# Two-layer decoder: attention, quantized FFN, linear attention, and routed experts

A Trainium2 kernel in raw Bass, and a series of changes to it. Each change is traced through the code, then its result is given.

The kernel runs 2048 tokens of width 128 as four chunks of 512, two chunks per pass, so `PASSES` is 2. Each of the two streams has its own SBUF buffers and four of the eight PSUM banks. Every compute engine holds a generator per stream for the whole network, and `weave` interleaves the two into one instruction queue inside a `Fori`. TensorE projects, transposes and scores, ScalarE evacuates and spreads, VectorE does rotations, softmax steps and norms, and Pool does the reciprocal square roots of the token norms and adds biases into `resid`. Counting semaphores order all accesses across engines, and the sync engine loads, stores, and clears the per-pass semaphores between passes.

## The inputs

The reference program's inputs, by name, type and shape:

~~~text
x: float32 [32, 64, 128]
ctx_1024: float32 [32, 64, 128]
L0_attn_Wq: float32 [128, 128]
L0_attn_Wk: float32 [128, 128]
L0_attn_Wv: float32 [128, 128]
L0_attn_Wo: float32 [128, 128]
L0_xattn_Wq: float32 [128, 128]
L0_xattn_Wk: float32 [128, 128]
L0_xattn_Wv: float32 [128, 128]
L0_xattn_Wp: float32 [128, 128]
L0_xattn_bp: float32 [128]
L0_xattn_ln_g: float32 [8]
L0_xattn_ln_b: float32 [8]
L0_ffn_w_gate: float32 [352, 128]
L0_ffn_w_up: float32 [352, 128]
L0_ffn_w_down: float32 [128, 352]
L1_attn_cpe1_w: float32 [128, 1, 3]
L1_attn_cpe1_b: float32 [128]
L1_attn_norm1_g: float32 [128]
L1_attn_norm1_b: float32 [128]
L1_attn_in_w: float32 [128, 128]
L1_attn_in_b: float32 [128]
L1_attn_actp_w: float32 [128, 128]
L1_attn_actp_b: float32 [128]
L1_attn_dwc_w: float32 [128, 1, 3]
L1_attn_dwc_b: float32 [128]
L1_attn_qk_w: float32 [128, 256]
L1_attn_qk_b: float32 [256]
L1_attn_lepe_w: float32 [128, 1, 3]
L1_attn_lepe_b: float32 [128]
L1_attn_out_w: float32 [128, 128]
L1_attn_out_b: float32 [128]
L1_attn_cpe2_w: float32 [128, 1, 3]
L1_attn_cpe2_b: float32 [128]
L1_attn_norm2_g: float32 [128]
L1_attn_norm2_b: float32 [128]
L1_attn_fc1_w: float32 [128, 512]
L1_attn_fc1_b: float32 [512]
L1_attn_fc2_w: float32 [512, 128]
L1_attn_fc2_b: float32 [128]
L1_xattn_Wq: float32 [128, 128]
L1_xattn_bq: float32 [128]
L1_xattn_Wk: float32 [128, 128]
L1_xattn_bk: float32 [128]
L1_xattn_Wv: float32 [128, 128]
L1_xattn_bv: float32 [128]
L1_xattn_Wo: float32 [128, 128]
L1_xattn_bo: float32 [128]
L1_ffn_W_router: float32 [128, 8]
L1_ffn_W_gate: float32 [8, 128, 256]
L1_ffn_b_gate: float32 [8, 256]
L1_ffn_W_up: float32 [8, 128, 256]
L1_ffn_b_up: float32 [8, 256]
L1_ffn_W_out: float32 [8, 256, 128]
L1_ffn_b_out: float32 [8, 128]
~~~

## The kernel

This version passes the check below. Parts that the changes do not touch are left out, as marked.

~~~python
from contextlib import ExitStack
import numpy as np
import concourse.bass as bass
from concourse import mybir
F32 = mybir.dt.float32
BF16 = mybir.dt.bfloat16
I32 = mybir.dt.int32
U32 = mybir.dt.uint32
ALU = mybir.AluOpType
ACT = mybir.ActivationFunctionType
AX = mybir.AxisListType.X
B, S, D = 32, 64, 128
H, DK = 16, 8
P = 128
TILES = 4
TOK = TILES * P
SEQ = TOK // S
XBANK = -(-SEQ * 128 // 512)
CHUNKS = B * S // TOK
STREAMS = 2
PASSES = CHUNKS // STREAMS
GROUPS, GH = 4, 4
PAIRS = H // 2
EPS = 1e-5
FFN, FFN_PAD, BLOCK = 352, 384, 16
KC = FFN_PAD // P
HID = 512
EXPERTS, EM = 8, 256
ABOVE_TIE = float(np.float32(1.0 - 2.0 ** -23))
MAGIC = 1.5 * 2.0 ** 22
COLS = ["x_ln_g", "x_ln_b", "cpe1_b", "n1_g", "n1_b", "in_b", "actp_b", "dwc_b", "q_b", "k_b", "lepe_b",
        "out_b", "cpe2_b", "n2_g", "n2_b", "fc2_b", "bq", "bk", "bv",
        "cpe1_w0", "cpe1_w1", "cpe1_w2", "dwc_w0", "dwc_w1", "dwc_w2", "lepe_w0", "lepe_w1", "lepe_w2",
        "cpe2_w0", "cpe2_w1", "cpe2_w2"]
COL = {n: k for k, n in enumerate(COLS)}
MATS = ["a0_q", "a0_qs", "a0_k", "a0_ks", "a0_v", "a0_o", "a1_q", "a1_k", "a1_v", "a1_o",
        "in", "actp", "q", "k", "out", "a2_q", "a2_k", "a2_v", "a2_o"]
MAT = {n: k for k, n in enumerate(MATS)}
TABLES = [("ident", P), ("rope", P), ("diag", P), ("cos_q", S), ("sin_q", S), ("cos_k", S), ("sin_k", S),
          ("head", H), ("member", GH), ("iota", EXPERTS)]
TAB, _w = {}, 0
for _n, _c in TABLES:
    TAB[_n] = (_w, _w + _c)
    _w += _c
TABLE_W = _w
WINDOW = 12
HEADS_NORM = 17
LATE = 11
def steps(*names):
    return {n: k + 1 for k, n in enumerate(names)}
BLOCK_PE = steps("n_turned 1", "n_back 1", "in_proj 1", "act_proj 1", "lk_proj 1", "lq_proj 1", "v_turned 1",
                 "roped 1", "roped 2", "kv_sum 1", "l_den 1", "l_num 1", "att_turned 1", "out_proj 1",
                 "n_turned 2", "n_back 2", "fc1_done 1", "fc1_done 2", "fc1_done 3", "fc1_done 4", "fc2_done 1")
BLOCK_ACT = steps("conv_mid 1", "n_here 1", "y_here 1", "conv_mid 2", "act_here 1", "xi_here 1",
                  "elu_parts 1", "elu_parts 2", "vz_here 1", "conv_mid 3", "rope_here 1", "rope_here 2",
                  "conv_mid 4", "n_here 2", "gelu_here 1", "gelu_here 2", "gelu_here 3", "gelu_here 4")
BLOCK_DVE = steps("conv_left 1", "conv_done 1", "n_stat 1", "n_mean 1", "n_done 1", "conv_left 2", "conv_done 2",
# ... lines 58 to 60 left out
BLOCK_POOL = steps("n_eps 1", "n_rstd 1", "n_eps 2", "n_rstd 2")
ORDER = {
# ... lines 63 to 86 left out
def spans_of(numbers):
    spans = []
    for n in sorted(numbers):
        if spans and spans[-1].stop == n:
            spans[-1] = range(spans[-1].start, n + 1)
        else:
            spans.append(range(n, n + 1))
    return spans
def weave(first, second, order):
    turns = (first, second)
    for k, count in enumerate(order):
        for _ in range(count):
            next(turns[k % 2], None)
    for t in turns:
        at_once(t)
def at_once(program):
    for _ in program:
        pass
class Stream:
    pass
def decoder(nc, x_in, ctx_in, mats_in, cols_in, fp4_gu_in, fp4_d_in, fc1_in, fc1b_in, fc2_in, bp_in, bo_in,
            router_in, wg_in, wu_in, eb_in, wo_in, bout_in, tables_in, cmask_in, identb_in, out):
    with ExitStack() as ctx:
        def sb(name, shape, dt=F32):
            return ctx.enter_context(nc.sbuf_tensor(name, shape, dt))
        def sem(name):
            return ctx.enter_context(nc.semaphore(name))
        cleared = []
        def placed(t, at, *shape):
            size = int(np.prod(shape))
            letters = "abc"[:len(t.shape) - 1]
            flat = t[(slice(None),) * len(t.shape)].rearrange(f"p {' '.join(letters)} -> p ({' '.join(letters)})")
            assert at + size <= flat.shape[1]
            names = "uvw"[:len(shape)]
            return flat[:, at:at + size].rearrange(f"p ({' '.join(names)}) -> p {' '.join(names)}",
                                                   **dict(zip(names, shape)))
        def signal(name):
            s = sem(name)
            cleared.append(s)
            return s
# ... lines 127 to 147 left out
        ps = ctx.enter_context(nc.psum_tensor("ps", [P, 8, 512], F32))
        def stream(k):
            name = f"s{k}_"
            h = Stream()
            h.ps = ps[:, 4 * k:4 * k + 4, :]
            h.xin = sb(name + "xin", [P, TILES, P])
            h.cin = sb(name + "cin", [P, TILES, P])
            h.x = sb(name + "x", [P, TILES, P])
            h.xT = sb(name + "xT", [P, TOK])
            h.cT = sb(name + "cT", [P, TOK])
            h.resid = sb(name + "resid", [P, TILES, P])
            h.qT = sb(name + "qT", [P, TOK])
            h.kT = sb(name + "kT", [P, TOK])
            h.q4 = sb(name + "q4", [P, GROUPS, TOK])
            h.k4 = sb(name + "k4", [P, SEQ, GH, S])
            h.v2_all = sb(name + "v2", [P, SEQ * H + WINDOW - 2, DK + 1])
            h.v2 = h.v2_all[:, 0:SEQ * H, :].rearrange("p (b h) e -> p b h e", h=H)
            h.probs = sb(name + "probs", [P, 2, H, S])
            h.pT = sb(name + "pT", [P, 2, PAIRS, P])
            h.row_max = sb(name + "row_max", [P, 2, H])
            h.rden = sb(name + "rden", [P, 2, H])
            h.heads = sb(name + "heads", [P, 2, P])
            h.headsT = sb(name + "headsT", [P, 2, P])
            h.r = sb(name + "r", [P, 2, P])
            h.st = sb(name + "st", [P, 2, 6])
            h.mv = sb(name + "mv", [P, 2, 2])
# ... lines 174 to 236 left out
            h.pT_here = signal(name + "pT_here")
            h.mixed = signal(name + "mixed")
            h.den_here = signal(name + "den_here")
            h.heads_here = signal(name + "heads_here")
            h.heads_turned = signal(name + "heads_turned")
            h.headsT_here = signal(name + "headsT_here")
            h.projected = signal(name + "projected")
            h.ct_turned = signal(name + "ct_turned")
            h.ct_here = signal(name + "ct_here")
            h.rot = signal(name + "rot")
            h.hln = signal(name + "hln")
            h.squared = signal(name + "squared")
            h.qk_turned = signal(name + "qk_turned")
            h.fq = signal(name + "fq")
            h.ffn_x = signal(name + "ffn_x")
            h.gated = signal(name + "gated")
            h.silu_here = signal(name + "silu_here")
            h.hidden = signal(name + "hidden")
            h.hq_here = signal(name + "hq_here")
            h.hq_turned = signal(name + "hq_turned")
            h.hT_here = signal(name + "hT_here")
            h.logits = signal(name + "logits")
            h.rt = signal(name + "rt")
            h.r_exp = signal(name + "r_exp")
            h.ew_here = signal(name + "ew_here")
# ... lines 262 to 277 left out
        QW = 2 * KC * P
# ... lines 279 to 281 left out
        def col(name):
            return cols[:, COL[name]:COL[name] + 1]
        def mat(name):
            return mats[:, MAT[name], :]
        def tab(name):
            a, b = TAB[name]
            return tabs[:, a:b]
        def seqs(t):
            return t.rearrange("p (b n) -> p b n", n=S)
        def tile(t):
            return slice(P * t, P * t + P)
# ... lines 293 to 296 left out
        fp4_here = sem("fp4_here")
        late_here = sem("late_here")
        last_stored = sem("last_stored")
        zeros_set = sem("zeros_set")
        v_ones_set = sem("v_ones_set")
        conv_mids_set = sem("conv_mids_set")
        v_zeros_set = sem("v_zeros_set")
        consts_set = sem("consts_set")
        once = sem("once")
        fp4_w_ready = sem("fp4_w_ready")
        fp4_w_turned = sem("fp4_w_turned")
        fp4_w_here = sem("fp4_w_here")
        ENGINES = ("pe", "act", "dve", "pool")
        through = {e: signal("through_" + e) for e in ENGINES}
        opened = {e: sem("opened_" + e) for e in ENGINES}
        spans = spans_of([s.num for s in cleared])
        block = ctx.enter_context(nc.Block())
        @block.sync
        def _(sp):
            def tiles(dram, c, k):
                return dram.rearrange("(c k t p) d -> c k p t d", k=STREAMS, t=TILES, p=P)[c, k]
            def load(c, k):
                sp.dma_start(streams[k].cin[:, :, :], tiles(ctx_in, c, k)).then_inc(streams[k].c_here, 16)
                sp.dma_start(streams[k].xin[:, :, :], tiles(x_in, c, k)).then_inc(streams[k].x_here, 16)
            def prefetch(c):
                for k, h in enumerate(streams):
                    sp.wait_ge(h.summed, TILES)
                    sp.sem_clear(h.c_here)
                    sp.sem_clear(h.x_here)
                    load(c, k)
            def close_pass():
                for t in through.values():
                    sp.wait_ge(t, 1)
                for span in spans:
                    sp.sem_clear(span)
            def open_pass():
                for t in opened.values():
                    sp.sem_inc(t, 1)
# ... lines 335 to 337 left out
            sp.dma_start(fp4_d, fp4_d_in).then_inc(fp4_here, 16)
            sp.dma_start(identb[:, :], identb_in).then_inc(tabs_here, 16)
            for k in range(STREAMS):
                load(0, k)
            sp.dma_start(mats[:, :, :], mats_in).then_inc(mats_here, 16)
            sp.dma_start(cmask[:, :], cmask_in).then_inc(mask_here, 16)
            late = ((bp[:, :], bp_in.partition_broadcast(P)), (bo[:, :], bo_in.partition_broadcast(P)),
                    (fc1[:, :], fc1_in), (fc1b[:, :], fc1b_in), (fc2[:, :, :], fc2_in),
# ... lines 346 to 359 left out
            for k, h in enumerate(streams):
                sp.wait_ge(h.x_new, 6 * TILES)
                sp.wait_ge(h.stored, 16)
                sp.dma_start(tiles(out, PASSES - 1, k), h.x[:, :, :]).then_inc(last_stored, 16)
            sp.wait_ge(last_stored, 16 * STREAMS)
        @block.tensor
        def _(pe):
            def turn_x(h, sub, src, bank):
                yield
                for t in range(TILES):
                    if sub:
                        pe.wait_ge(h.x_new, (sub - 1) * TILES + t + 1)
                    ins = pe.transpose(h.ps[:, bank, tile(t)], src[:, t, :], ident)
                ins.then_inc(h.xt_turned, 1)
            def values(h, src, w, bank):
                for b in range(SEQ):
                    for half in range(2):
                        ins = pe.matmul(h.ps[S * half:S * half + S, bank + b // 4, tile(b % 4)],
                                        src[:, S * b:S * b + S], mat(w), start=True, stop=True)
                ins.then_inc(h.v_proj, 1)
            def attention_tiles(h, n, sub, causal, w_out, tail={}):
                base = n * TILES
                def turn_probs(t, part):
                    yield
                    pe.wait_ge(h.exped, base + t + 1)
                    if n or t or part:
                        pe.wait_ge(h.pT_here, 2 * (base + t) + part)
                    for j in range(4):
                        ins = pe.transpose(h.ps[:, 2, tile(j)],
                                           h.probs[:, t % 2, 8 * part + 2 * j:8 * part + 2 * j + 2, :]
                                           .rearrange("p h k -> p (h k)"), ident)
                    ins.then_inc(h.p_turned, 1)
                def score(t, part):
                    bank = part
                    if causal:
                        pe.matmul(h.ps[:, bank, :].rearrange("p (h k) -> p h k", k=S), identb[:, :],
                                  cmask[:, :].rearrange("p (o k) -> p o k", o=1).to_broadcast([P, 8, S]),
                                  start=True, stop=False, skip_group_check=True)
                    for g in (2 * part, 2 * part + 1):
                        for b in range(2):
                            sq = 2 * t + b
                            ins = pe.matmul(h.ps[S * b:S * b + S, bank, 256 * (g % 2):256 * (g % 2) + 256],
                                            h.q4[:, g, S * sq:S * sq + S],
                                            h.k4[:, sq, :, :].rearrange("p m k -> p (m k)"),
                                            start=not causal, stop=True, skip_group_check=True)
                    return ins
                for u in range(TILES + 5):
                    if 0 <= u - 4 < TILES:
                        yield
                        pe.wait_ge(h.headsT_here, base + u - 3)
                        if u - 3 < TILES:
                            pe.wait_ge(h.heads_here, base + u - 2)
                        pe.matmul(h.ps[:, 3, P:2 * P], h.headsT[:, u % 2, :], mat(w_out),
                                  start=True, stop=True).then_inc(h.projected, 1)
                    if 0 <= u - 1 < TILES:
                        yield from turn_probs(u - 1, 0)
                    if u < TILES:
                        if u == 0:
                            pe.wait_ge(h.q4_here, n + 1)
                            pe.wait_ge(h.k4_here, n + 1)
                            pe.wait_ge(h.v2_here, n + 1)
                        else:
                            yield
                            pe.wait_ge(h.shifted, base + u)
                        score(u, 0)
                    if 0 <= u - 3 < TILES:
                        yield
                        pe.wait_ge(h.heads_here, base + u - 2)
                        if u - 3 >= 1:
                            pe.wait_ge(h.summed, sub * TILES + u - 3)
                        pe.transpose(h.ps[:, 3, 0:P], h.heads[:, (u - 3) % 2, :], ident).then_inc(h.heads_turned, 1)
                    if u < TILES:
                        score(u, 1).then_inc(h.scores, 1)
                    if 0 <= u - 1 < TILES:
                        yield from turn_probs(u - 1, 1)
                    if 0 <= u - 2 < TILES:
                        t = u - 2
                        yield
                        pe.wait_ge(h.pT_here, 2 * (base + t) + 2)
                        if u - 3 >= 0:
                            pe.wait_ge(h.headsT_here, base + u - 2)
                        if u - 4 >= 0:
                            pe.wait_ge(h.summed, sub * TILES + u - 3)
                        for j in range(PAIRS):
                            for b in range(2):
# ... lines 445 to 452 left out
            def project_tokens(h, j, src, w, sig):
                for t in range(TILES):
                    ins = pe.matmul(h.ps[:, j, tile(t)], src[:, tile(t)], mat(w), start=True, stop=True)
                ins.then_inc(sig, 1)
            def keys_ahead(h):
                yield
                pe.wait_ge(h.shifted, TILES)
                project_tokens(h, 1, h.cT, "a1_k", h.k_proj)
            def turn_heads(h, j):
                yield
                pe.wait_ge(h.hln, HEADS_NORM * (2 - j))
                for t in range(TILES):
                    ins = pe.transpose(h.ps[:, j, tile(t)], h.qk[j][:, H * t:H * t + H, :].rearrange("p h d -> p (h d)"),
                                       ident)
                ins.then_inc(h.qk_turned, 1)
            def self_attention(h):
# ... lines 469 to 479 left out
                pe.matmul(h.ps[:, 0, 0:TOK], mat("a0_q"), h.xT[:, :], start=True, stop=True)
                pe.matmul(h.ps[:, 1, 0:TOK], mat("a0_qs"), h.xT[:, :], start=True, stop=True).then_inc(h.q_proj, 1)
                pe.matmul(h.ps[:, 2, 0:TOK], mat("a0_k"), h.xT[:, :], start=True, stop=True)
                pe.matmul(h.ps[:, 3, 0:TOK], mat("a0_ks"), h.xT[:, :], start=True, stop=True).then_inc(h.k_proj, 1)
                yield
                pe.wait_ge(h.q_here, 1)
                values(h, h.xT, "a0_v", 0)
                yield
                pe.wait_ge(h.k_here, 1)
                pe.wait_ge(zeros_set, STREAMS)
                pe.wait_ge(v_ones_set, 1)
                yield from attention_tiles(h, 0, 0, True, "a0_o", {1: keys_ahead})
                yield from turn_heads(h, 1)
            def cross_attention(h):
                yield from turn_x(h, 1, h.x, 2)
                yield
                pe.wait_ge(h.xt_here, 2)
                project_tokens(h, 0, h.xT, "a1_q", h.q_proj)
                values(h, h.cT, "a1_v", 2)
                yield from turn_heads(h, 0)
                yield from attention_tiles(h, 1, 1, False, "a1_o")
            def ffn(h):
# ... lines 502 to 506 left out
                for u in range(TILES + 3):
# ... lines 508 to 527 left out
                    if 0 <= u - 1 < TILES:
# ... lines 529 to 535 left out
                        ins.then_inc(h.hq_turned, 1)
            def turn_tokens(h, src, bank):
                for t in range(TILES):
                    ins = pe.transpose(h.ps[:, bank, tile(t)], src[:, tile(t)], ident)
                return ins
            def turn_back(h, n, bank):
                yield
                pe.wait_ge(h.block_dve, BLOCK_DVE[f"n_done {n + 1}"])
                for t in range(TILES):
                    ins = pe.transpose(h.ps[:, bank, tile(t)], h.nt[:, t, :], ident)
                ins.then_inc(h.block_pe, 1)
            def linear_block(h):
# ... lines 548 to 553 left out
                pe.wait_ge(h.block_act, BLOCK_ACT["n_here 1"])
                pe.matmul(h.ps[:, 3, 0:TOK], mat("in"), h.xn[:, :], start=True, stop=True).then_inc(h.block_pe, 1)
                pe.matmul(h.ps[:, 0, 0:TOK], mat("actp"), h.xn[:, :], start=True, stop=True).then_inc(h.block_pe, 1)
                yield
                pe.wait_ge(h.block_act, BLOCK_ACT["xi_here 1"])
                pe.matmul(h.ps[:, 1, 0:TOK], mat("k"), h.xi[:, :], start=True, stop=True).then_inc(h.block_pe, 1)
                pe.matmul(h.ps[:, 2, 0:TOK], mat("q"), h.xi[:, :], start=True, stop=True).then_inc(h.block_pe, 1)
                turn_tokens(h, h.xi, 3).then_inc(h.block_pe, 1)
                yield
# ... lines 563 to 567 left out
                pe.wait_ge(h.block_dve, BLOCK_DVE["lqk_here 2"])
                pe.matmul(h.ps[:, 1, 0:TOK], tab("rope"), h.l_q[:, :], start=True, stop=True).then_inc(h.block_pe, 1)
                yield
                pe.wait_ge(h.block_act, BLOCK_ACT["rope_here 1"])
# ... lines 572 to 595 left out
                pe.wait_ge(h.block_dve, BLOCK_DVE["mix_here 2"])
                pe.matmul(h.ps[:, 3, 0:TOK], mat("out"), h.y0[:, :], start=True, stop=True).then_inc(h.block_pe, 1)
                pe.matmul(h.ps[:, 1, 0:TOK], mat("a2_k"), h.cT[:, :], start=True, stop=True).then_inc(h.k_proj, 1)
                yield
                pe.wait_ge(h.block_dve, BLOCK_DVE["x2_here 1"])
# ... lines 601 to 610 left out
                def fc1_part(m):
                    yield
                    if m >= 2:
                        pe.wait_ge(h.block_act, BLOCK_ACT[f"gelu_here {m - 1}"])
                    pe.matmul(h.ps[:, 2 + m % 2, 0:TOK], fc1[:, tile(m)], h.xn[:, :], start=True, stop=True).then_inc(h.block_pe, 1)
                def fc2_part(m):
                    yield
                    pe.wait_ge(h.block_act, BLOCK_ACT[f"gelu_here {m + 1}"])
                    return pe.matmul(h.ps[:, 0, 0:TOK], fc2[:, m, :], h.gel[:, m, :], start=m == 0, stop=m == HID // P - 1)
# ... lines 620 to 633 left out
            def causal_cross_attention(h):
                yield from turn_x(h, 4, h.x, 3)
                yield
                pe.wait_ge(h.xt_here, 5)
                pe.matmul(h.ps[:, 0, 0:TOK], mat("a2_q"), h.xT[:, :], start=True, stop=True).then_inc(h.q_proj, 1)
                yield from attention_tiles(h, 2, 4, True, "a2_o")
            def experts(h):
# ... lines 641 to 680 left out
            def network(h):
                yield from self_attention(h)
                yield from cross_attention(h)
                yield from ffn(h)
                yield from linear_block(h)
                yield from causal_cross_attention(h)
                yield from experts(h)
# ... lines 688 to 703 left out
        def _(act):
            def take_x(h, n, bank):
                yield
                act.wait_ge(h.xt_turned, n)
                act.activation(h.xT[:, :], h.ps[:, bank, 0:TOK], ACT.Copy).then_inc(h.xt_here, 1)
            def take_values(h, n, bank):
                yield
                act.wait_ge(h.v_proj, n + 1)
                act.wait_ge(v_ones_set, 1)
                for half in range(2):
                    rows = slice(S * half, S * half + S)
                    for q in range(XBANK):
                        ins = act.activation(
                            h.v2[rows, 4 * q:4 * q + 4, half::2, 0:DK],
                            h.ps[rows, bank + q, :].rearrange("p (b j s d) -> p b j s d", b=4, s=2, d=DK)[:, :, :, half, :],
                            ACT.Copy)
                ins.then_inc(h.v2_here, 1)
            def spread_queries(h, n):
                yield
                act.wait_ge(h.q_here, n + 1)
                act.wait_ge(zeros_set, STREAMS)
                for g in range(GROUPS):
                    rows = slice(32 * g, 32 * g + 32)
                    ins = act.activation(h.q4[rows, g, :], h.qT[rows, :], ACT.Copy)
                ins.then_inc(h.q4_here, 1)
            def spread_keys(h, n):
                yield
                act.wait_ge(h.k_here, n + 1)
                for m in range(GH):
                    ins = act.activation(h.k4[:, :, m, :], seqs(h.kT[:, :]), ACT.Copy, scale=tab("member")[:, m:m + 1])
                ins.then_inc(h.k4_here, 1)
            def square_heads(h, j):
                yield
                act.wait_ge(h.hln, HEADS_NORM * (1 - j) + 3)
                act.activation(h.qk2[j], h.qk[j], ACT.Square).then_inc(h.squared, 1)
            def gain_heads(h, j, dst, sig):
                yield
                act.wait_ge(h.qk_turned, 2 - j)
                act.activation(dst[:, :], h.ps[:, j, 0:TOK], ACT.Identity, scale=col("x_ln_g"), bias=col("x_ln_b")).then_inc(sig, 1)
            def attention_tiles(h, n, bias=None, tail={}):
                base = n * TILES
                def take_probs(t, part):
                    yield
                    act.wait_ge(h.p_turned, 2 * (base + t) + part + 1)
                    if t >= 2:
                        act.wait_ge(h.mixed, base + t - 1)
                    act.activation(h.pT[:, t % 2, 4 * part:4 * part + 4, :].rearrange("p j q -> p (j q)"), h.ps[:, 2, :],
                                   ACT.Copy).then_inc(h.pT_here, 1)
                for u in range(TILES + 5):
                    if 0 <= u - 1 < TILES:
# ... lines 754 to 771 left out
            def self_attention(h):
                yield
                act.wait_ge(h.ct_turned, 1)
                act.activation(h.cT[:, :], h.ps[:, 0, 0:TOK], ACT.Copy).then_inc(h.ct_here, 1)
                yield from take_x(h, 1, 3)
                yield from spread_queries(h, 0)
# ... lines 778 to 782 left out
            def cross_attention(h):
                yield from take_x(h, 2, 2)
                yield from take_values(h, 1, 2)
                yield from square_heads(h, 0)
                yield from gain_heads(h, 0, h.qT, h.q_here)
                yield from spread_queries(h, 1)
                yield from attention_tiles(h, 1)
            def ffn(h):
                yield from take_x(h, 3, 3)
                for u in range(TILES + 3):
# ... lines 793 to 798 left out
                    if 0 <= u - 1 < TILES:
# ... lines 800 to 802 left out
                        if t >= 2:
                            act.wait_ge(h.projected, 2 * TILES + t - 1)
                        act.activation(h.hT[:, t % 2, :], h.ps[:, 2, 0:FFN_PAD], ACT.Copy).then_inc(h.hT_here, 1)
            def linear_block(h):
                yield
                act.wait_ge(h.xt_turned, 4)
                act.wait_ge(conv_mids_set, 1)
                act.activation(h.a0[:, :], h.ps[:, 0, 0:TOK], ACT.Identity, scale=cw1[:, 0:1], bias=col("cpe1_b")).then_inc(h.block_act, 1)
                act.activation(h.xT[:, :], h.ps[:, 0, 0:TOK], ACT.Copy).then_inc(h.xt_here, 1)
                yield
                act.wait_ge(h.block_pe, BLOCK_PE["n_back 1"])
                act.activation(h.xn[:, :], h.ps[:, 2, 0:TOK], ACT.Identity, scale=col("n1_g"), bias=col("n1_b")).then_inc(h.block_act, 1)
                yield
                act.wait_ge(h.block_pe, BLOCK_PE["in_proj 1"])
                act.activation(h.y0[:, :], h.ps[:, 3, 0:TOK], ACT.Identity, bias=col("in_b")).then_inc(h.block_act, 1)
                yield
                act.wait_ge(h.block_act, BLOCK_ACT["y_here 1"])
                act.activation(h.y1[:, :], h.y0[:, :], ACT.Identity, scale=col("dwc_w1"), bias=col("dwc_b")).then_inc(h.block_act, 1)
                yield
                act.wait_ge(h.block_pe, BLOCK_PE["act_proj 1"])
# ... lines 823 to 826 left out
                for which, bank, bias, dst, e in (("lk_proj 1", 1, "k_b", h.l_k, h.e_k), ("lq_proj 1", 2, "q_b", h.l_q, h.e_q)):
                    yield
                    act.wait_ge(h.block_pe, BLOCK_PE[which])
                    act.activation(dst[:, :], h.ps[:, bank, 0:TOK], ACT.Relu, bias=col(bias))
                    act.activation(e[:, :], h.ps[:, bank, 0:TOK], ACT.Exp, bias=col(bias)).then_inc(h.block_act, 1)
                yield
                act.wait_ge(h.block_pe, BLOCK_PE["v_turned 1"])
# ... lines 834 to 838 left out
                act.wait_ge(h.block_act, BLOCK_ACT["xi_here 1"])
                act.activation(h.lep[:, :], h.xi[:, :], ACT.Identity, scale=col("lepe_w1"), bias=col("lepe_b")).then_inc(h.block_act, 1)
                yield
                act.wait_ge(h.block_pe, BLOCK_PE["roped 1"])
                act.activation(h.k_rope[:, :, :].rearrange("p t e -> p (t e)"), h.ps[:, 0, 0:TOK], ACT.Copy).then_inc(h.block_act, 1)
                yield
                act.wait_ge(h.block_pe, BLOCK_PE["roped 2"])
                act.activation(h.q_rope[:, :], h.ps[:, 1, 0:TOK], ACT.Copy).then_inc(h.block_act, 1)
                yield
                act.wait_ge(h.block_dve, BLOCK_DVE["x2_here 1"])
                act.activation(h.a0[:, :], h.a1[:, :], ACT.Identity, scale=cw1[:, 1:2], bias=col("cpe2_b")).then_inc(h.block_act, 1)
                yield from take_values(h, 2, 2)
                yield
                act.wait_ge(h.block_pe, BLOCK_PE["n_back 2"])
                act.activation(h.xn[:, :], h.ps[:, 1, 0:TOK], ACT.Identity, scale=col("n2_g"), bias=col("n2_b")).then_inc(h.block_act, 1)
                for m in range(HID // P):
                    yield
# ... lines 856 to 858 left out
            def causal_cross_attention(h):
                yield from take_x(h, 5, 3)
                yield from spread_queries(h, 2)
                yield from attention_tiles(h, 2, col("bv"))
            def experts(h):
# ... lines 864 to 867 left out
                for n in range(2 * EXPERTS):
# ... lines 869 to 873 left out
                    if n == 1:
                        yield
                        act.wait_ge(h.ew_turned, 1)
                        act.activation(h.ewT[:, :], h.ps[0:EXPERTS, 3, 0:TOK], ACT.Copy).then_inc(h.ewT_here, 1)
            def network(h):
                yield from self_attention(h)
                yield from cross_attention(h)
                yield from ffn(h)
                yield from linear_block(h)
                yield from causal_cross_attention(h)
                yield from experts(h)
# ... lines 885 to 888 left out
            act.activation(d_w[:, :, :], ps[:, 2, 0:KC * P].rearrange("p (c n) -> p c n", n=P),
                           ACT.Copy).then_inc(fp4_w_here, 1)
            act.wait_ge(late_here, 16 * LATE)
            with act.Fori(0, PASSES):
# ... lines 893 to 897 left out
        def _(dve):
# ... lines 899 to 903 left out
                def over(t):
                    return t.rearrange("p (b o) -> p b o", o=1).to_broadcast([P, blocks, BLOCK])
# ... lines 906 to 942 left out
            def norm_x(h, sub, t, src=None):
                yield
                dve.wait_ge(h.rstd_here, sub * TILES + t + 1)
                dve.tensor_scalar(h.x[:, t, :], h.r[:, t % 2, :] if src is None else src,
                                  h.mv[:, t % 2, 0:1], h.rs[:, t % 2:t % 2 + 1], ALU.subtract, ALU.mult).then_inc(h.x_new, 1)
# ... lines 948 to 997 left out
            def self_attention(h):
                yield from rotated(h, 0, h.q_proj, h.qT, h.q_here, 0, "q")
                yield from rotated(h, 1, h.k_proj, h.kT, h.k_here, 2, "k")
                dve.wait_ge(h.stored, 16)
                centre, invert, scale = heads_norm(h, 1)
                yield from attention_tiles(h, 0, 0, h.xin, {1: centre, 2: invert, 3: scale})
            def heads_norm(h, j):
                c = HEADS_NORM * (1 - j)
                G = TILES * H
                src = h.ps[:, j, 0:TOK].rearrange("p (h d) -> p h d", d=DK)
                def over(t):
                    return t.rearrange("p (h o) -> p h o", o=1).to_broadcast([P, G, DK])
# ... lines 1010 to 1048 left out
                def scale(h):
                    yield from newton(c + 13)
                    yield
                    dve.wait_ge(h.hln, c + 16)
                    dve.tensor_tensor(h.qk[j], h.qk[j], over(h.qky), ALU.mult).then_inc(h.hln, 1)
                return centre, invert, scale
            def cross_attention(h):
                for part in heads_norm(h, 0):
                    yield from part(h)
                yield from attention_tiles(h, 1, 1, h.resid, {2: lambda h: quantize_x(h, 0)})
# ... lines 1059 to 1095 left out
            def ffn_weights(h):
                gu3 = fp4_gu.rearrange("p c (b k) -> p (c b) k", k=BLOCK)
                ins = yield from quantize(h, gu3, gu3, 2 * KC * P // BLOCK, once, 0)
                ins.then_inc(once, 1)
                dve.wait_ge(once, 9)
                d3 = fp4_d.rearrange("p (b k) -> p b k", k=BLOCK)
                ins = yield from quantize(h, d3, d3, FFN_PAD // BLOCK, once, 9)
                ins.then_inc(fp4_w_ready, 1)
                dve.wait_ge(fp4_w_ready, 1)
            def taps(h, n, dst, src, w):
                yield
                dve.wait_ge(h.block_act, BLOCK_ACT[f"conv_mid {n + 1}"])
                dve.scalar_tensor_tensor(seqs(dst)[:, :, 1:S], seqs(src)[:, :, 0:S - 1], col(w + "_w0"),
                                         seqs(dst)[:, :, 1:S], ALU.mult, ALU.add).then_inc(h.block_dve, 1)
                yield
                dve.wait_ge(h.block_dve, BLOCK_DVE[f"conv_left {n + 1}"])
                dve.scalar_tensor_tensor(seqs(dst)[:, :, 0:S - 1], seqs(src)[:, :, 1:S], col(w + "_w2"),
                                         seqs(dst)[:, :, 0:S - 1], ALU.mult, ALU.add).then_inc(h.block_dve, 1)
# ... lines 1114 to 1198 left out
            def causal_cross_attention(h):
                yield
                dve.wait_ge(h.q_proj, 3)
                dve.tensor_scalar(h.qT[:, :], h.ps[:, 0, 0:TOK], col("bq"), float(DK) ** -0.5, ALU.add, ALU.mult).then_inc(h.q_here, 1)
                yield from attention_tiles(h, 2, 4, h.resid)
            def experts(h):
                count = [0]
                def step(ins):
                    count[0] += 1
                    ins.then_inc(h.rt, 1)
                    yield
                    dve.wait_ge(h.rt, count[0])
                def over(t):
                    return t.to_broadcast([P, TILES, EXPERTS])
                def flat(k):
                    return h.small[:, :, k:k + 1].rearrange("p t o -> p (t o)")
# ... lines 1215 to 1249 left out
                def add_expert(e):
                    yield
                    dve.wait_ge(h.e_out, e + 1)
                    for t in range(TILES):
                        dve.wait_ge(h.e_acc, TILES * e + t + 1)
                        dve.scalar_tensor_tensor(h.acc[:, t, :], h.ps[:, 2, tile(t)], h.ew[:, t, e:e + 1], h.acc[:, t, :],
                                                 ALU.mult, ALU.add).then_inc(h.e_acc, 1)
# ... lines 1257 to 1275 left out
                for u in range(TILES + 1):
                    if u < TILES:
                        n = 5 * TILES + u + 1
                        yield
                        dve.wait_ge(h.e_acc, TILES * EXPERTS + u + 1)
                        dve.wait_ge(h.x_new, n - 2)
                        dve.bn_stats(h.st[:, u % 2, :], h.acc[:, u, :]).then_inc(h.stat, 1)
# ... lines 1283 to 1287 left out
            def network(h):
                yield from self_attention(h)
                yield from cross_attention(h)
                yield from ffn(h)
                yield from linear_block(h)
                yield from causal_cross_attention(h)
                yield from experts(h)
# ... lines 1295 to 1303 left out
            dve.tensor_scalar(cw1[:, 0:1], col("cpe1_w1"), 1.0, None, ALU.add)
            dve.tensor_scalar(cw1[:, 1:2], col("cpe2_w1"), 1.0, None, ALU.add).then_inc(conv_mids_set, 1)
            dve.wait_ge(fp4_here, 32)
            at_once(ffn_weights(streams[0]))
# ... lines 1308 to 1314 left out
        def _(pool):
            def rstd(h, sub, t):
                n = sub * TILES + t + 1
                yield
                pool.wait_ge(h.mean_here, n)
                pool.tensor_tensor(h.rs[:, t % 2:t % 2 + 1], h.mv[:, t % 2, 1:2], eps[:, 0:1], ALU.add).then_inc(h.eps_added, 1)
                yield
                pool.wait_ge(h.eps_added, n)
                pool.tensor_tensor(h.rs[:, t % 2:t % 2 + 1], h.rs[:, t % 2:t % 2 + 1], minus_half[:, 0:1],
                                   ALU.pow).then_inc(h.rstd_here, 1)
            def block_rstd(h, n):
                yield
                pool.wait_ge(h.block_dve, BLOCK_DVE[f"n_mean {n + 1}"])
                pool.tensor_tensor(h.nrs[:, :].rearrange("p (t o) -> p t o", o=1), h.nmv[:, :, 1:2],
                                   eps[:, :].rearrange("p (t o) -> p t o", o=1), ALU.add).then_inc(h.block_pool, 1)
                yield
                pool.wait_ge(h.block_pool, BLOCK_POOL[f"n_eps {n + 1}"])
                pool.tensor_tensor(h.nrs[:, :], h.nrs[:, :], minus_half[:, :], ALU.pow).then_inc(h.block_pool, 1)
            def residual(h, sub, bias):
                yield
                for t in range(TILES):
                    pool.wait_ge(h.x_new, (sub - 1) * TILES + t + 1)
                pool.tensor_tensor(h.resid[:, :, :], h.x[:, :, :],
                                   bias[:, :].rearrange("p (o d) -> p o d", o=1).to_broadcast([P, TILES, P]),
                                   ALU.add).then_inc(h.resid_here, 1)
            def norms(h, sub):
                for t in range(TILES):
                    yield from rstd(h, sub, t)
            def network(h):
                yield from norms(h, 0)
                yield from residual(h, 1, bp)
                yield from norms(h, 1)
                yield from norms(h, 2)
                yield from block_rstd(h, 0)
                yield from block_rstd(h, 1)
                yield from norms(h, 3)
                yield from residual(h, 4, bo)
                yield from norms(h, 4)
                yield from norms(h, 5)
            pool.memset(minus_half[:, :], -0.5).then_inc(consts_set, 1)
            pool.memset(eps[:, :], EPS).then_inc(consts_set, 1)
            for h in streams:
                pool.memset(h.q4[:, :, :], 0.0)
                pool.memset(h.vz[:, :, :, :], 0.0).then_inc(zeros_set, 1)
            pool.wait_ge(consts_set, 2)
            pool.wait_ge(late_here, 16 * LATE)
            with pool.Fori(0, PASSES):
                pool.wait_ge(opened["pool"], 1)
                pool.sem_clear(opened["pool"])
                weave(network(streams[0]), network(streams[1]), ORDER["pool"])
                pool.drain().then_inc(through["pool"], 1)
def _tables():
    c = np.arange(P)
    t = {"ident": np.eye(P)}
    theta = 1.0 / 10000.0 ** (np.arange(P // 2) / (P // 2))
    rope = np.zeros((P, P))
    k = np.arange(P // 2)
    rope[2 * k, 2 * k], rope[2 * k + 1, 2 * k] = np.cos(theta), -np.sin(theta)
    rope[2 * k, 2 * k + 1], rope[2 * k + 1, 2 * k + 1] = np.sin(theta), np.cos(theta)
    t["rope"] = rope
    t["diag"] = c[:, None] // DK == c[None, :] // DK
    angle = np.arange(S)[None, :] * (10000.0 ** (-(c % DK // 2) * (2.0 / DK)))[:, None]
    sign = np.where(c % 2 == 0, -1.0, 1.0)[:, None]
    t["cos_k"], t["sin_k"] = np.cos(angle), sign * np.sin(angle)
    t["cos_q"], t["sin_q"] = t["cos_k"] / np.sqrt(DK), t["sin_k"] / np.sqrt(DK)
    t["head"] = c[:, None] // DK == np.arange(H)[None, :]
    t["member"] = c[:, None] // DK % GH == np.arange(GH)[None, :]
    t["iota"] = np.broadcast_to(np.arange(EXPERTS), (P, EXPERTS))
    q = c % S
    causal = np.where(np.arange(S)[None, :] <= q[:, None], 0.0, -1e30)
    return np.concatenate([t[n].astype(np.float32) for n, _ in TABLES], axis=1), causal, np.eye(P)
def kernel(**inputs):
    import concourse.bacc as bacc
    from concourse.bass_utils import run_bass_kernel_spmd
    a = {k: np.asarray(v) for k, v in inputs.items()}
    l0, l1 = "L0_attn_", "L1_attn_"
    swap = np.arange(P) ^ 1
    mats = {"a0_q": a[l0 + "Wq"].T, "a0_qs": a[l0 + "Wq"][swap].T, "a0_k": a[l0 + "Wk"].T, "a0_ks": a[l0 + "Wk"][swap].T,
            "a0_v": a[l0 + "Wv"].T, "a0_o": a[l0 + "Wo"].T,
            "a1_q": a["L0_xattn_Wq"].T, "a1_k": a["L0_xattn_Wk"].T, "a1_v": a["L0_xattn_Wv"].T, "a1_o": a["L0_xattn_Wp"].T,
            "in": a[l1 + "in_w"], "actp": a[l1 + "actp_w"], "q": a[l1 + "qk_w"][:, 0:P], "k": a[l1 + "qk_w"][:, P:],
            "out": a[l1 + "out_w"],
            "a2_q": a["L1_xattn_Wq"].T, "a2_k": a["L1_xattn_Wk"].T, "a2_v": a["L1_xattn_Wv"].T, "a2_o": a["L1_xattn_Wo"].T}
    col = {"x_ln_g": np.tile(a["L0_xattn_ln_g"], H), "x_ln_b": np.tile(a["L0_xattn_ln_b"], H),
           "n1_g": a[l1 + "norm1_g"], "n1_b": a[l1 + "norm1_b"], "n2_g": a[l1 + "norm2_g"], "n2_b": a[l1 + "norm2_b"],
           "q_b": a[l1 + "qk_b"][0:P], "k_b": a[l1 + "qk_b"][P:],
           "bq": a["L1_xattn_bq"], "bk": a["L1_xattn_bk"], "bv": a["L1_xattn_bv"]}
    for n in ("cpe1", "dwc", "lepe", "cpe2", "in", "actp", "out", "fc2"):
        col[n + "_b"] = a[f"{l1}{n}_b"]
    for n in ("cpe1", "dwc", "lepe", "cpe2"):
        for k in range(3):
            col[f"{n}_w{k}"] = a[f"{l1}{n}_w"][:, 0, k]
    def rows(w, chunks):
        return w.reshape(chunks, P, -1).transpose(1, 0, 2)
    pad = ((0, FFN_PAD - FFN), (0, 0))
# ... lines 1410 to 1427 left out
    for name, v in arrays.items():
        v = np.ascontiguousarray(v)
        feed["in_" + name] = v
        aps.append(nc.dram_tensor("in_" + name, v.shape, mybir.dt.from_np(v.dtype), kind="ExternalInput").ap())
    out = nc.dram_tensor("out_x", (B * S, D), F32, kind="ExternalOutput").ap()
# ... lines 1433 to 1436 left out
~~~

## The check

Each version is built for the chip and then run in the instruction-level simulator with its race detector on. The run must end, and the outputs must be finite and agree with the reference within bounds. A version can fail by a data race (a PSUM bank conflict among them), a semaphore race, a deadlock, NaN or inf, wrong values, a read of memory that it has not written, or a refusal by the build. The simulator fills memory that was never written with NaN and refuses most reads of bytes that still belong to an earlier tile.

## Change 1, to the kernel above

~~~diff
--- before.py
+++ after.py
@@ -1373,6 +1373,7 @@
     rope[2 * k, 2 * k + 1], rope[2 * k + 1, 2 * k + 1] = np.sin(theta), np.cos(theta)
     t["rope"] = rope
     t["diag"] = c[:, None] // DK == c[None, :] // DK
+    t["centre"] = t["ident"] - t["diag"] / DK
     angle = np.arange(S)[None, :] * (10000.0 ** (-(c % DK // 2) * (2.0 / DK)))[:, None]
     sign = np.where(c % 2 == 0, -1.0, 1.0)[:, None]
     t["cos_k"], t["sin_k"] = np.cos(angle), sign * np.sin(angle)
@@ -1391,7 +1392,7 @@
     swap = np.arange(P) ^ 1
     mats = {"a0_q": a[l0 + "Wq"].T, "a0_qs": a[l0 + "Wq"][swap].T, "a0_k": a[l0 + "Wk"].T, "a0_ks": a[l0 + "Wk"][swap].T,
             "a0_v": a[l0 + "Wv"].T, "a0_o": a[l0 + "Wo"].T,
-            "a1_q": a["L0_xattn_Wq"].T, "a1_k": a["L0_xattn_Wk"].T, "a1_v": a["L0_xattn_Wv"].T, "a1_o": a["L0_xattn_Wp"].T,
+            "a1_q": a["L0_xattn_Wq"], "a1_k": a["L0_xattn_Wk"], "a1_v": a["L0_xattn_Wv"].T, "a1_o": a["L0_xattn_Wp"].T,
             "in": a[l1 + "in_w"], "actp": a[l1 + "actp_w"], "q": a[l1 + "qk_w"][:, 0:P], "k": a[l1 + "qk_w"][:, P:],
             "out": a[l1 + "out_w"],
             "a2_q": a["L1_xattn_Wq"].T, "a2_k": a["L1_xattn_Wk"].T, "a2_v": a["L1_xattn_Wv"].T, "a2_o": a["L1_xattn_Wo"].T}
~~~

The change adds a `"centre"` entry to the dictionary in `_tables` and passes `L0_xattn_Wq` and `L0_xattn_Wk` as `a1_q` and `a1_k` without the transpose. Two things are to be checked: whether the packed tables still match the `TAB` offsets built from `TABLES`, and whether `a1_q` and `a1_k` have the orientation that `project_tokens` needs as its moving operand.

`_tables` ends with `np.concatenate([t[n].astype(np.float32) for n, _ in TABLES], axis=1)`, and `TAB` is filled from that same list. `TABLES` has ten names and `"centre"` is not among them. The new 128 by 128 array is made on the host and never packed, so the table width and every offset hold.

`project_tokens` calls `pe.matmul(h.ps[:, j, tile(t)], src[:, tile(t)], mat(w), start=True, stop=True)`. The Trainium skill's TensorE page gives a matmul as `lhsT.T @ rhs`, so element (token, e) is the sum over d of src[d, token] times mat[d, e]. The rows of the matrix must be input features. `values` puts `"a1_v"` in the same operand place, and that one is packed as `a["L0_xattn_Wv"].T`.

With `a["L0_xattn_Wq"]` and `a["L0_xattn_Wk"]` packed raw, the rows are output features, and PE computes x @ W where x @ W.T is meant. Both shapes are 128 by 128, so nothing refuses it. Queries and keys of all 512 tokens of every chunk are finite but wrong, the cross-attention weights follow them, and the error travels through every later layer into `out`.

Verdict: it gives wrong values.

Result: the version gave wrong values.

~~~text
output 0 (32, 64, 128): relative error 1.135e+00 (under 2e-2 is asked for); farthest at (16, 24, 87): -4.059621334075928 for 1.6459449529647827
~~~

## Change 2, to the kernel above

~~~diff
--- before.py
+++ after.py
@@ -37,7 +37,7 @@
         "in", "actp", "q", "k", "out", "a2_q", "a2_k", "a2_v", "a2_o"]
 MAT = {n: k for k, n in enumerate(MATS)}
 TABLES = [("ident", P), ("rope", P), ("diag", P), ("cos_q", S), ("sin_q", S), ("cos_k", S), ("sin_k", S),
-          ("head", H), ("member", GH), ("iota", EXPERTS)]
+          ("head", H), ("member", GH), ("side", 2), ("iota", EXPERTS)]
 TAB, _w = {}, 0
 for _n, _c in TABLES:
     TAB[_n] = (_w, _w + _c)
@@ -158,7 +158,7 @@
             h.resid = sb(name + "resid", [P, TILES, P])
             h.qT = sb(name + "qT", [P, TOK])
             h.kT = sb(name + "kT", [P, TOK])
-            h.q4 = sb(name + "q4", [P, GROUPS, TOK])
+            h.q4 = sb(name + "q4", [P, 2, TOK])
             h.k4 = sb(name + "k4", [P, SEQ, GH, S])
             h.v2_all = sb(name + "v2", [P, SEQ * H + WINDOW - 2, DK + 1])
             h.v2 = h.v2_all[:, 0:SEQ * H, :].rearrange("p (b h) e -> p b h e", h=H)
@@ -389,18 +389,21 @@
                                            h.probs[:, t % 2, 8 * part + 2 * j:8 * part + 2 * j + 2, :]
                                            .rearrange("p h k -> p (h k)"), ident)
                     ins.then_inc(h.p_turned, 1)
-                def score(t, part):
-                    bank = part
+                def score(t):
+                    quarters = [(half, b) for half in range(2) for b in range(2)]
                     if causal:
-                        pe.matmul(h.ps[:, bank, :].rearrange("p (h k) -> p h k", k=S), identb[:, :],
-                                  cmask[:, :].rearrange("p (o k) -> p o k", o=1).to_broadcast([P, 8, S]),
-                                  start=True, stop=False, skip_group_check=True)
-                    for g in (2 * part, 2 * part + 1):
-                        for b in range(2):
+                        for half, b in quarters:
+                            rows = slice(S * half, S * half + S)
+                            pe.matmul(h.ps[S * b:S * b + S, half, :].rearrange("p (h k) -> p h k", k=S), identb[rows, rows],
+                                      cmask[rows, :].rearrange("p (o k) -> p o k", o=1).to_broadcast([S, 8, S]),
+                                      start=True, stop=False, skip_group_check=True)
+                    for side in range(2):
+                        for half, b in quarters:
                             sq = 2 * t + b
-                            ins = pe.matmul(h.ps[S * b:S * b + S, bank, 256 * (g % 2):256 * (g % 2) + 256],
-                                            h.q4[:, g, S * sq:S * sq + S],
-                                            h.k4[:, sq, :, :].rearrange("p m k -> p (m k)"),
+                            rows = slice(S * half, S * half + S)
+                            ins = pe.matmul(h.ps[S * b:S * b + S, half, 256 * side:256 * side + 256],
+                                            h.q4[rows, side, S * sq:S * sq + S],
+                                            h.k4[rows, sq, :, :].rearrange("p m k -> p (m k)"),
                                             start=not causal, stop=True, skip_group_check=True)
                     return ins
                 for u in range(TILES + 5):
@@ -421,15 +424,13 @@
                         else:
                             yield
                             pe.wait_ge(h.shifted, base + u)
-                        score(u, 0)
+                        score(u).then_inc(h.scores, 1)
                     if 0 <= u - 3 < TILES:
                         yield
                         pe.wait_ge(h.heads_here, base + u - 2)
                         if u - 3 >= 1:
                             pe.wait_ge(h.summed, sub * TILES + u - 3)
                         pe.transpose(h.ps[:, 3, 0:P], h.heads[:, (u - 3) % 2, :], ident).then_inc(h.heads_turned, 1)
-                    if u < TILES:
-                        score(u, 1).then_inc(h.scores, 1)
                     if 0 <= u - 1 < TILES:
                         yield from turn_probs(u - 1, 1)
                     if 0 <= u - 2 < TILES:
@@ -721,10 +722,8 @@
             def spread_queries(h, n):
                 yield
                 act.wait_ge(h.q_here, n + 1)
-                act.wait_ge(zeros_set, STREAMS)
-                for g in range(GROUPS):
-                    rows = slice(32 * g, 32 * g + 32)
-                    ins = act.activation(h.q4[rows, g, :], h.qT[rows, :], ACT.Copy)
+                for side in range(2):
+                    ins = act.activation(h.q4[:, side, :], h.qT[:, :], ACT.Copy, scale=tab("side")[:, side:side + 1])
                 ins.then_inc(h.q4_here, 1)
             def spread_keys(h, n):
                 yield
@@ -1354,7 +1353,6 @@
             pool.memset(minus_half[:, :], -0.5).then_inc(consts_set, 1)
             pool.memset(eps[:, :], EPS).then_inc(consts_set, 1)
             for h in streams:
-                pool.memset(h.q4[:, :, :], 0.0)
                 pool.memset(h.vz[:, :, :, :], 0.0).then_inc(zeros_set, 1)
             pool.wait_ge(consts_set, 2)
             pool.wait_ge(late_here, 16 * LATE)
@@ -1379,6 +1377,7 @@
     t["cos_q"], t["sin_q"] = t["cos_k"] / np.sqrt(DK), t["sin_k"] / np.sqrt(DK)
     t["head"] = c[:, None] // DK == np.arange(H)[None, :]
     t["member"] = c[:, None] // DK % GH == np.arange(GH)[None, :]
+    t["side"] = c[:, None] // (DK * GH) % 2 == np.arange(2)[None, :]
     t["iota"] = np.broadcast_to(np.arange(EXPERTS), (P, EXPERTS))
     q = c % S
     causal = np.where(np.arange(S)[None, :] <= q[:, None], 0.0, -1e30)
~~~

The change cuts `q4` to two masked slices filled through a `side` table, drops its memset and ACT's `zeros_set` wait, and scores each tile with 64-row matmuls issued together. Two things are to be checked: whether each `score` quarter sums exactly each head's rows onto the mask in that head's PSUM columns, and whether remaining waits order every `q4`, `vz` and score-bank access.

`side` keeps rows with c // 32 % 2 == side, and `member` keeps rows with c // 8 % 4 == m. In the 64 rows of one `half`, eight rows survive both: head 8*half + 4*side + m. It lands in bank `half`, columns from 256*side + 64*m, so matmuls on the two row halves never write the same bank. For the mask, `identb[rows, rows]` is a 64-row identity, and `cmask` depends on c % S only. Its `start=True` writes all 512 columns of the quarter's 64 partitions, and both sides add onto them. Without a mask, side 1's start clears written-bits and no data (the Trainium skill's PSUM page), so side 0 stays. Each quarter is exact.

ACT alone writes `q4`, both slices on all partitions, and PE waits for `q4_here` at n + 1. Refills wait for `q_here` 2 and 3, which rest on PE steps behind the earlier scores. The `vz` memsets bring `zeros_set` to 2. PE waits for that before its first `attention_tiles`, and ACT's `vz` step waits for PE's later `v_turned 1`. From u = 1 on, both score banks sit behind `shifted` at base + u, the count with which `keys_ahead` takes bank 1; at u = 0 the kernel above already issued both parts with no wait between them. `scores` rises once per tile, on the last matmul, and matmuls complete in program order.

Verdict: it passes the check.

Result: the version passed the check.

## Change 3, on top of change 2

~~~diff
--- before.py
+++ after.py
@@ -1353,6 +1353,7 @@
             pool.memset(minus_half[:, :], -0.5).then_inc(consts_set, 1)
             pool.memset(eps[:, :], EPS).then_inc(consts_set, 1)
             for h in streams:
+                pool.memset(h.q4[:, :, :], 0.0)
                 pool.memset(h.vz[:, :, :, :], 0.0).then_inc(zeros_set, 1)
             pool.wait_ge(consts_set, 2)
             pool.wait_ge(late_here, 16 * LATE)
~~~

The change has the Pool engine zero the two-slice `q4` of each stream again, before its memset of `vz` that increments `zeros_set`. Two things are to be checked: whether the `q4` memset is ordered before ACT's first write of `q4` in `spread_queries`, and whether the matmuls in `score` read `q4` only after both writers have finished.

Pool's order for stream 0 is the new memset of `h.q4`, then the memset of `h.vz` with `.then_inc(zeros_set, 1)`. In the version it starts from, `spread_queries` has one wait, `act.wait_ge(h.q_here, n + 1)`, and then writes `h.q4[:, side, :]`. `q_here` 1 follows `q_proj`, which PE signals from its `a0_q` and `a0_qs` matmuls. PE's `pe.wait_ge(zeros_set, STREAMS)` stands later, behind `k_here`, so it is no link in that chain. `consts_set` belongs to the two memsets in front and says nothing of `q4`. Nothing orders the memset against ACT's write.

The reads in `score` are covered: PE waits for `q4_here` 1, which ACT raises, and for `zeros_set` 2. Each Q7 core works its queue in order, so a finished `vz` memset implies a finished `q4` memset.

That orders both writers before PE, but not one writer against the other. In the first pass, ACT's side 0 copy writes 512 of the 1024 columns that the memset of stream 0's `q4` also writes. A memset landing last would zero the queries on a chip too. The race detector stops at that ACT write.

Verdict: it fails with a data race.

Result: the version failed with a data race.

~~~text
RaceCondition: Single-core race (core 0)
WRITE(s0_q4) without proper synchronization with prior op WRITE(s0_q4) which is Pool instruction #7, but this WRITE is only synchronized with Pool instructions through #4.
Prior Instruction I-4273 :  PL Memset out=[dt.float32@s0_q4_set:[[1024, 128], [1, 1024]]] mode=Const constant=0 
Current Instruction I-2147 : ACT Activation wait:S[s0_q_here]>=1 out=[dt.float32@s0_q4_set:[[1024, 128], [1, 512]]] in=[dt.float32@s0_qT_set:[[512, 128], [1, 512]], 0, dt.float32@tabs_set+660:[[670, 128], [1, 1]], 0] func=ActivationFunctionType.Copy 
~~~
